# A change to a kernel

A Trainium2 kernel in raw Bass. Each change is traced through the code before it is run; then its result is given, and at the end why.

## The inputs

The reference program's inputs, by name, type and shape:

~~~text
x: float32 [4, 256, 256]
ctx_2048: float32 [4, 256, 256]
L0_ffn_gate_w: float32 [64, 256]
L0_ffn_e_bias: float32 [64]
L0_ffn_gate_proj: float32 [64, 176, 256]
L0_ffn_up_proj: float32 [64, 176, 256]
L0_ffn_down_proj: float32 [64, 256, 176]
L0_ffn_shared_gate_w: float32 [352, 256]
L0_ffn_shared_up_w: float32 [352, 256]
L0_ffn_shared_down_w: float32 [256, 352]
~~~

## The kernel

This version passes the check below. Parts that the changes do not touch are left out, as marked.

~~~python
import concourse.bass as bass
from concourse import mybir
from contextlib import ExitStack
def xattn_moe_kernel(
    nc: bass.Bass,
    x: bass.AP,
    ctx_kn: bass.AP,
    gate_kn: bass.AP,
    e_bias: bass.AP,
    w_gu: bass.AP,
    w_down: bass.AP,
    ws_gu: bass.AP,
    ws_down: bass.AP,
    xfw: bass.AP,
    planes: bass.AP,
    out: bass.AP,
):
    fp32, fp32r, bf16, fp16, i32 = mybir.dt.float32, mybir.dt.float32r, mybir.dt.bfloat16, mybir.dt.float16, mybir.dt.int32
    ALU = mybir.AluOpType
    ACT = mybir.ActivationFunctionType
    X = mybir.AxisListType.X
    P = 128
    T, H = x.shape
    BATCH = ctx_kn.shape[0]
    E = gate_kn.shape[1]
    I = w_down.shape[1]
    GU = 2 * I
    C = T // P
    CPB = C // BATCH
    HC = C // 2
    KB = H // P
    TOPK, NGROUP, TOPG = 8, 8, 4
    GSZ = E // NGROUP
    ROW = H + 2 * E
    LN_EPS, FP8_MAX, ACT_EPS, W_EPS, SCALE = 1e-5, 448.0, 1e-4, 1e-6, 2.5
    I0 = I // 2
    IS = ws_down.shape[0]
    SW = [min(P, IS - a) for a in range(0, IS, P)]
    NS = len(SW)
    TH = T // 2
    assert E & (E - 1) == 0
    assert I0 <= P and I % 2 == 0
    MAX_SLOTS = (T * TOPK + E * (P - 1)) // P
    R = 4
    LAST = 4
    CL = C // LAST
    BLOCK = 8
    QUADS = -(-MAX_SLOTS // R)
    AHEAD = R + 2
    COLS = max(R * QUADS + AHEAD, R * (QUADS + 1) + 3)
    HALF = 127.0 / 256.0
    ROUND = 1.5 * 2.0 ** 23
    ctx = ExitStack()
    with ctx:
        def sb(name, shape, dt=fp32):
            return ctx.enter_context(nc.sbuf_tensor(name, shape, dt))
        def sem(name):
            return ctx.enter_context(nc.semaphore(name))
# ... lines 59 to 69 left out
        xc = sb("xc", [P, C * H + BATCH * KB * H])
# ... lines 71 to 82 left out
        early = sb("early", [P, 3 * C * H])
# ... lines 84 to 99 left out
        early_c = sb("early_c", [P, 2 * C * H])
        cv = early_c[:, 0:C * H]
        cm = early_c[:, C * H:2 * C * H]
        att = sb("att", [P, 3, H])
        cq_flat = cq.rearrange("p a n -> p (a n)")
        HALF_C = BATCH * KB * H // 2
        early_t = sb("early_t", [P, 4 * H])
        xqT = early_t[:, :].bitcast(bf16).rearrange("p (c k t) -> p c k t", c=C, k=KB)
        x1 = sb("x1", [P, C, H])
# ... lines 109 to 141 left out
        oh_p = xc[:, 0:C * P * TOPK // 2].bitcast(fp16).rearrange("p (c q k) -> p c q k", c=C, k=TOPK)
        oh_s = early[:, 0:C * 8 * COLS // 2].bitcast(fp16).rearrange("p (c j k) -> p c j k", c=C, k=TOPK)
        oh_j_f = sb("oh_j_f", [P, C * COLS * TOPK // 2])
        oh_j = oh_j_f[:, :].bitcast(fp16).rearrange("p (c j k) -> p c j k", c=C, k=TOPK)
        slot_ge = sb("slot_ge", [E, COLS])
        used_ge = sb("used_ge", [E, E + 1])
        padv = sb("padv", [P, COLS])
        pad_at = sb("pad_at", [P, -(-COLS // R), R])
        idx_tab = sb("idx_tab", [P, COLS], i32)
# ... lines 151 to 158 left out
        s_silu = early[:, 3 * C * H - 2 * TH:3 * C * H].rearrange("p (b t) -> p b t", b=2)
        s_up = early_q[:, :].rearrange("p (b t) -> p b t", b=2)
        s_int = sb("s_int", [P, 2 * NS, TH])
        s_out = sb("s_out", [P, 2, H])
        fin = x1
        gu_ring = early_c[:, 0:R * KB * GU].rearrange("p (r n) -> p r n", r=R)
        d_ring = sb("d_ring", [I0, R, 2, H])
# ... lines 166 to 175 left out
        iT = early_c[0:I0, R * KB * GU:R * KB * GU + 4 * P].rearrange("p (b s t) -> p b s t", b=2, s=2)
        y = early_cq[:, :].rearrange("p (r h) -> p r h", r=R)
        RANKS = TOPK * H
        s_int_f = s_int[:, :, :].rearrange("p u t -> p (u t)")
        homes = [(early, 3), (xc, 2), (oh_j_f, 2), (s_int_f, 1)]
        back = [home[:, n * RANKS:(n + 1) * RANKS].rearrange("p (k h) -> p k h", k=TOPK) for home, count in homes for n in range(count)]
        bank = [ctx.enter_context(nc.psum_tensor(f"bank{b}", [P, 512], fp32)) for b in range(8)]
        XT, GB, IT, OB = bank[0:2], bank[2:4], bank[4:6], bank[6:8]
        ld_x = [sem(f"ld_x{h}") for h in range(2)]
        ld_c, ld_gate, ld_bias, ld_sh = (sem(n) for n in ("ld_c", "ld_gate", "ld_bias", "ld_sh"))
        cqs_ok, dqq_ok, qs_ok, qv_ok, cq2_ok = (sem(n) for n in ("cqs_ok", "dqq_ok", "qs_ok", "qv_ok", "cq2_ok"))
        made = sem("made")
        dve = sem("dve")
        ln_var, ln_std = sem("ln_var"), sem("ln_std")
        camax_ok, camaxT_ok, cmx_v, cmx_ok, cbc_ok = (sem(n) for n in ("camax_ok", "camaxT_ok", "cmx_v", "cmx_ok", "cbc_ok"))
        cv_ok, cm_ok, cq_ok, t_ok, tx_ok = (sem(n) for n in ("cv_ok", "cm_ok", "cq_ok", "t_ok", "tx_ok"))
# ... lines 192 to 194 left out
        ohs_ok, ohj_ok, ohp_ok = (sem(n) for n in ("ohs_ok", "ohj_ok", "ohp_ok"))
        tab_ps, ge_ok, slot_ps, regs_ok, tabs_ok = (sem(n) for n in ("tab_ps", "ge_ok", "slot_ps", "regs_ok", "tabs_ok"))
        rows_st, cw_ok, zero_ok = sem("rows_st"), sem("cw_ok"), sem("zero_ok")
        sh_fin_v = sem("sh_fin_v")
        sh_gu, sh_act, sh_up, sh_int, sh_out, sh_outc, sh_fin = (
            sem(n) for n in ("sh_gu", "sh_act", "sh_up", "sh_int", "sh_out", "sh_outc", "sh_fin"))
        row_in = [sem(f"row_in{r}") for r in range(R)]
        gu_in = [sem(f"gu_in{r}") for r in range(R)]
        d_in = [sem(f"d_in{r}") for r in range(R)]
# ... lines 204 to 209 left out
        rhi_ok, ghi_ok, glo_ok = sem("rhi_ok"), sem("ghi_ok"), sem("glo_ok")
        rT_ps, rT_ok, gu_ps, silu_ok, inter_ok, iT_ps, iT_ok, out_ps, y_ok = (
            sem(n) for n in ("rT_ps", "rT_ok", "gu_ps", "silu_ok", "inter_ok", "iT_ps", "iT_ok", "out_ps", "y_ok"))
# ... lines 213 to 215 left out
        def chunks(dram, cols=None):
            return dram[0:T, 0:(cols or dram.shape[1])].rearrange("(c p) h -> p c h", p=P)
        ATT_BUFFER = [0, 1, 2, 0, 1, 0, 1, 0]
        ATT_BANKS = [(4, 6), (5, 7), (0, 1)]
        ATT_AFTER = {c: max(d for d in range(c) if ATT_BUFFER[d] == ATT_BUFFER[c])
                     for c in range(C) if ATT_BUFFER[c] in ATT_BUFFER[:c]}
        MADE = 19
        def loop_over_quads(eng, quads, quad):
            with eng.Fori(0, QUADS, BLOCK) as first:
                with eng.If(first < quads):
                    with eng.Fori(first, first + BLOCK, 2) as pair:
                        for n in range(2):
                            i = (pair + n).with_bounds(min_val=0, max_val=QUADS - 1)
                            with eng.If(i < quads):
                                quad(i, n)
        def load_gu(eng, e, r):
            eng.dma_start(gu_ring[:, r, :], w_gu[bass.ds(e, 1), :, :].rearrange("a p n -> (a p) n")).then_inc(gu_in[r], 16)
        def load_down(eng, e, r):
            eng.dma_start(d_ring[:, r, :, :], w_down[bass.ds(e, 1), :, :].rearrange("a (s p) h -> p (a s) h", p=I0)).then_inc(d_in[r], 16)
        def quads_of(eng):
            return eng.value_load(sizes[0:1, 0:1], min_val=1, max_val=QUADS)
        SLOT_ROWS = [(0, COLS), (COLS, COLS), (2 * COLS, E + 1), (2 * COLS + E + 1, E + 1)]
        SHARED = ["u0", "u1", "u2", "d0", "u3", "d1", "u4", "d2", "u5", "d3", "d4", "d5", "d6", "d7"]
        ONE_HOTS_AT = {"u3": [0], "d1": [1, 2], "u4": [3, 4], "d2": [5, 6], "u5": [7]}
        def gather(pool, r):
            pool.wait_ge(rows_st, 48)
            pool.sem_inc(pool_go, 1)
            pool.indirect_dma_start(
                out=rows[:, r, :], out_offset=None, in_=xfw,
                in_offset=bass.IndirectOffsetOnAxis(ap=gidx[:, r:r + 1], axis=0),
                bounds_check=T + R * P - 1, oob_is_err=True).then_inc(row_in[r], 16)
        def add_chunk(pool, c):
            pool.wait_ge(sh_outc, c + 1)
            pool.tensor_tensor(fin[:, c, :], s_out[:, c % 2, :], x1[:, c, :], ALU.add).then_inc(sh_fin, 1)
        def vector_out(v, c):
            v.wait_ge(sh_out, c + 1)
            v.tensor_tensor(fin[:, c, :], OB[c % 2][:, 0:H], x1[:, c, :], ALU.add).then_inc(sh_fin_v, 1)
        def shared_out(act, c):
            act.wait_ge(sh_out, c + 1)
            if c >= 2:
                act.wait_ge(sh_fin, c - 1)
            act.activation(s_out[:, c % 2, :], OB[c % 2][:, 0:H], ACT.Copy).then_inc(sh_outc, 1)
        def rows_high(act, b):
            act.activation(r_hi[:, b, :, :], XT[b][:, 0:H].rearrange("p (k t) -> p k t", k=KB), ACT.Copy).then_inc(rhi_ok, 1)
        def number(eng, register):
            return eng.snap(register, min_val=0, max_val=E - 1)
        def four_registers(eng, name):
            return [eng.alloc_register(f"{name}{r}") for r in range(R)]
        def load_quad(eng, registers, quad, numbers_only=False):
            part = quad_tab[0:1, bass.ds(quad, 1), (1 if numbers_only else 0):2, :]
            eng.load(registers, part.rearrange("p q a r -> p (q a r)"))
        def weights_high(act, nth, b):
            act.activation(gu_hi[:, b:b + 1, :], gu_ring[:, bass.ds(nth % R, 1), :], ACT.Copy).then_inc(ghi_ok, 1)
        def weights_low(v, nth, b, count):
            v.wait_ge(ghi_ok, count)
            v.tensor_tensor(gu_lo[:, b:b + 1, :], gu_ring[:, bass.ds(nth % R, 1), :], gu_hi[:, b:b + 1, :].bitcast(fp32),
                            ALU.subtract).then_inc(glo_ok, 1)
        def rows_low(v, b, count):
            v.wait_ge(rhi_ok, count)
            v.tensor_tensor(r_lo[:, b, :, :], XT[b][:, 0:H].rearrange("p (k t) -> p k t", k=KB), r_hi[:, b, :, :].bitcast(fp32),
                            ALU.subtract).then_inc(rT_ok, 1)
        def copy_weight(v, e, r, place):
            v.tensor_copy(sidx[:, place:place + 1], rows[:, r, bass.ds(e + (H + E), 1)])
            v.tensor_copy(wcol[:, place:place + 1], rows[:, r, bass.ds(e + H, 1)]).then_inc(wcol_ok, 1)
        def combine(v, r, count):
            v.wait_ge(silu_ok, count)
            b = r % 2
            v.tensor_tensor(inter[:, b, :], silu[:, b, :], GB[b][:, I:GU], ALU.mult).then_inc(inter_ok, 1)
        def shared_gate(act, u):
            act.wait_ge(sh_gu, u + 1)
            if u >= 2:
                act.wait_ge(sh_int, u - 1)
            w = SW[u % NS]
            act.activation(s_silu[0:w, u % 2, :], bank[2 + 2 * (u % 2)][0:w, :], ACT.Silu).then_inc(sh_act, 1)
            act.activation(s_up[0:w, u % 2, :], bank[3 + 2 * (u % 2)][0:w, :], ACT.Copy).then_inc(sh_up, 1)
        @block.sync
        def _(sp):
# ... lines 293 to 309 left out
            def used_expert(n):
                return sp.value_load(used_tab[0:1, bass.ds(n, 1)], min_val=0, max_val=E - 1)
            def first_slot(n):
                return sp.value_load(first_tab[0:1, bass.ds(n, 1)], min_val=1, max_val=MAX_SLOTS)
            def announce(loaded, place, loads, there):
                sp.wait_ge(loaded[place], loads * 16)
                sp.sem_inc(there, 1)
# ... lines 317 to 337 left out
            with sp.Fori(0, E // R - 1) as i:
                with sp.If(i < rings):
                    e, first = used_expert(i * R + R), first_slot(i * R + 1)
                    for r in range(R):
                        e_next, first_next = used_expert(i * R + (R + r + 1)), first_slot(i * R + (r + 2))
                        sp.wait_ge(glo_ok, first_next)
                        load_gu(sp, e_next, (r + 1) % R)
                        announce(gu_in, r, i + 2, gu_there)
# ... lines 346 to 350 left out
            announce(d_in, R - 1, rings + 1, down_there)
            for r in range(R):
                sp.wait_ge(y_st[r], quads * 16 + 16)
            for c in range(C):
                sp.dma_start(back[c], planes[c * TOPK * P:(c + 1) * TOPK * P, :].rearrange("(p k) h -> p k h", k=TOPK)).then_inc(back_in[c], 16)
            for c in range(C):
                sp.wait_ge(y_sum, c + 1)
                sp.dma_start(out[c * P:(c + 1) * P, :], fin[:, c, :]).then_inc(done, 16)
            sp.wait_ge(done, 16 * C)
        @block.gpsimd
        def _(pool):
            steps = [0]
            def step(ins):
                steps[0] += 1
                ins.then_inc(made, 1)
            def cut(t, pattern, mult, op, fill):
                pool.affine_select(out=t, in_=t, compare_op=op, fill=fill, base=0, pattern=pattern,
                                   channel_multiplier=mult).then_inc(made, 1)
                steps[0] += 1
# ... lines 370 to 396 left out
            pool.wait_ge(made, MADE)
            for r in range(R):
                pool.dma_start(planes[TOPK * T + r * P:TOPK * T + (r + 1) * P, :], pad_row[:, r, 0:H]).then_inc(y_st[r], 16)
            pool.wait_ge(cv_ok, C * KB)
            pool.wait_ge(cm_ok, 1)
            pool.tensor_tensor(cv[:, 0:HALF_C], cv[:, 0:HALF_C], cm[:, 0:HALF_C], ALU.add).then_inc(cq_ok, 1)
            pool.wait_ge(cq_ok, 1)
            pool.tensor_tensor(cq_flat[:, 0:HALF_C], cv[:, 0:HALF_C], cm[:, 0:HALF_C], ALU.subtract).then_inc(cq_ok, 1)
            for c in range(C):
                pool.wait_ge(t_ok, KB * (c + 1))
                pool.tensor_tensor(att[:, ATT_BUFFER[c], :], att[:, ATT_BUFFER[c], :], x_sb[:, c, :], ALU.add).then_inc(tx_ok, 1)
            for what in SHARED[:-HC]:
                n = int(what[1])
                if what[0] == "u":
                    pool.wait_ge(sh_act, n + 1)
                    pool.wait_ge(sh_up, n + 1)
                    w = SW[n % NS]
                    pool.tensor_tensor(s_int[0:w, n, :], s_silu[0:w, n % 2, :], s_up[0:w, n % 2, :], ALU.mult).then_inc(sh_int, 1)
                else:
                    add_chunk(pool, n)
            for r in range(R):
                pool.wait_ge(gidx_ok, r + 1)
                gather(pool, r)
            for f in range(2):
                pool.wait_ge(gidx_ok, R + f + 1)
                gather(pool, f)
            quads = quads_of(pool)
            def quad(i, odd):
                for r in range(R):
                    pool.wait_ge(wcol_ok, i * R + (r + 3))
                    pool.wait_ge(gidx_ok, i * R + (r + AHEAD + 1))
                    gather(pool, (r + 2) % R)
                    pool.wait_ge(y_ok, i * R + (r + 1))
                    pool.sem_inc(pool_go, 1)
                    place = odd * R + r
                    pool.indirect_dma_start(
                        out=planes, out_offset=bass.IndirectOffsetOnAxis(ap=sidx[:, place:place + 1], axis=0),
                        in_=y[:, r, :], in_offset=None, bounds_check=TOPK * T + R * P - 1, oob_is_err=True).then_inc(y_st[r], 16)
            loop_over_quads(pool, quads, quad)
            for r in range(R):
                pool.wait_ge(row_in[r], quads * 16 + (32 if r < 2 else 16))
        @block.scalar
        def _(act):
# ... lines 440 to 452 left out
            def second_root(h):
                act.wait_ge(ln_var, 2 + h)
                act.activation(std[:, h * HC:(h + 1) * HC], var_e[:, h * HC:(h + 1) * HC], ACT.Sqrt).then_inc(ln_std, 1)
# ... lines 456 to 470 left out
            for h in range(2):
                for b in range(h * HC // 2, (h + 1) * HC // 2):
                    act.wait_ge(xfT_ps, b + 1)
                    act.activation(xfT[:, :, 2 * b * P:(2 * b + 2) * P].rearrange("p k (c t) -> p c k t", t=P),
                                   bank[b % 2][:, :].rearrange("p (c k t) -> p c k t", c=2, k=KB), ACT.Copy).then_inc(xfT_ok, 1)
                if h == 0:
                    second_root(1)
                act.wait_ge(logit_ps, h + 1)
                act.activation(scores[:, h * HC:(h + 1) * HC, :], bank[4 + h][:, 0:HC * E].rearrange(
                    "p (c e) -> p c e", c=HC), ACT.Sigmoid).then_inc(score_ok, 1)
            for what in SHARED[:-HC]:
                if what[0] == "u":
                    shared_gate(act, int(what[1]))
                else:
                    shared_out(act, int(what[1]))
                if what == "u3":
                    for h in range(2):
                        act.wait_ge(maskT_ps, h + 1)
                        act.activation(maskT[:, h * TH:(h + 1) * TH], bank[0][0:E, 0:TH], ACT.Copy).then_inc(maskT_ok, 1)
                for c in ONE_HOTS_AT.get(what, []):
                    act.wait_ge(ohs_ok, c + 1)
                    act.activation(oh_j[:, c, :, :], oh_s[:, c, :, :], ACT.Copy,
                                   scale=token1[:, c:c + 1]).then_inc(ohj_ok, 1)
            act.wait_ge(regs_ok, 1)
            quads = quads_of(act)
# ... lines 496 to 502 left out
            for f in range(2):
                act.wait_ge(rT_ps, f + 1)
                rows_high(act, f)
            act.wait_ge(gu_ps, 1)
            act.activation(silu[:, 0, :], GB[0][:, 0:I], ACT.Silu).then_inc(silu_ok, 1)
            nth = number(act, first_nths[2])
            act.wait_ge(gu_there, (nth & (E - 1)) + 1)
            weights_high(act, nth, 0)
            def quad(i, odd):
                for r in range(R):
                    act.wait_ge(iT_ps, i * R + (r + 1))
                    act.activation(iT[:, r % 2, :, :], IT[r % 2][0:I0, 0:2 * P].rearrange("p (s t) -> p s t", s=2),
                                   ACT.Copy).then_inc(iT_ok, 1)
                    act.wait_ge(rT_ps, i * R + (r + 3))
                    rows_high(act, r % 2)
                    nth = number(act, nths[r])
                    if r == R - 1:
                        load_quad(act, nths, i + 1, numbers_only=True)
                    act.wait_ge(gu_there, (nth & (E - 1)) + 1)
                    act.wait_ge(gu_ps, i * R + (r + 2))
                    act.activation(silu[:, (r + 1) % 2, :], GB[(r + 1) % 2][:, 0:I], ACT.Silu).then_inc(silu_ok, 1)
                    weights_high(act, nth, (r + 1) % 2)
                    act.wait_ge(y_st[r], i * 16 + 16)
                    act.wait_ge(out_ps, i * R + (r + 1))
                    place = odd * R + r
                    act.activation(y[:, r, :], OB[r % 2][:, 0:H], ACT.Copy, scale=wcol[:, place:place + 1]).then_inc(y_ok, 1)
            loop_over_quads(act, quads, quad)
        @block.vector
        def _(v):
            made_by = [0]
            def step(ins):
                made_by[0] += 1
                ins.then_inc(dve, 1)
            def settle():
                v.wait_ge(dve, made_by[0])
            def norm_stats(src, c0, c1):
                for c in range(c0, c1):
                    step(v.bn_stats(stats[:, c, :], src[:, c, :]))
                settle()
                for c in range(c0, c1):
                    step(v.bn_aggr(mv[:, c, :], stats[:, c, :]))
                settle()
                v.tensor_scalar(var_e[:, c0:c1], mv[:, c0:c1, 1], LN_EPS, None, ALU.add).then_inc(ln_var, 1)
            def norm_rstd(c0, c1, n):
                cs = slice(c0, c1)
                v.wait_ge(ln_var, n)
                v.wait_ge(ln_std, n)
                step(v.reciprocal(rstd[:, cs], std[:, cs]))
                settle()
                step(v.tensor_tensor(nt[:, cs], rstd[:, cs], rstd[:, cs], ALU.mult))
                settle()
                step(v.scalar_tensor_tensor(nt[:, cs], nt[:, cs], -0.5, var_e[:, cs], ALU.mult, ALU.mult))
                settle()
                step(v.scalar_tensor_tensor(rstd[:, cs], nt[:, cs], 1.5, rstd[:, cs], ALU.add, ALU.mult))
                settle()
            def normalise(dst, src, c):
                return v.tensor_scalar(dst[:, c, :], src[:, c, :], mv[:, c, 0:1], rstd[:, c:c + 1],
                                       ALU.subtract, ALU.mult)
            def magnitude(to, of):
                step(v.tensor_scalar(to.bitcast(i32), of.bitcast(i32), 0x7F800000, None, ALU.bitwise_and))
                settle()
                return v.tensor_scalar(to, to, 2.0 ** -6, 1.5 * 2.0 ** 20, ALU.max, ALU.mult)
            def scales(src, floor, mul, div, to):
                step(v.tensor_scalar(div[:, :], src, floor, None, ALU.max))
                settle()
                step(v.reciprocal(mul[:, :], div[:, :]))
                settle()
                v.tensor_scalar(mul[:, :], mul[:, :], FP8_MAX, None, ALU.mult).then_inc(to, 1)
                v.tensor_scalar(div[:, :], div[:, :], 1.0 / FP8_MAX, None, ALU.mult).then_inc(to, 1)
# ... lines 572 to 608 left out
            for h in range(2):
                es = slice(h * HC * H, (h + 1) * HC * H)
                if h == 1:
                    v.wait_ge(qv_ok, C * (KB - 1))
                step(magnitude(qm[:, es], qv[:, es]))
                if h == 0:
                    v.wait_ge(cv_ok, C * KB)
                    magnitude(cm, cv).then_inc(cm_ok, 1)
                settle()
                step(v.tensor_tensor(qv[:, es], qv[:, es], qm[:, es], ALU.add))
                settle()
                v.tensor_tensor(xq[:, h * HC:(h + 1) * HC, :].rearrange("p c n -> p (c n)"), qv[:, es], qm[:, es],
                                ALU.subtract).then_inc(xq_ok, 1)
            v.wait_ge(cm_ok, 1)
            step(v.tensor_tensor(cv[:, HALF_C:], cv[:, HALF_C:], cm[:, HALF_C:], ALU.add))
            settle()
            v.tensor_tensor(cq_flat[:, HALF_C:], cv[:, HALF_C:], cm[:, HALF_C:], ALU.subtract).then_inc(cq2_ok, 1)
            v.wait_ge(dqq_ok, CPB)
            def attend(c):
                v.wait_ge(att_ps, 2 * c + 2)
                v.wait_ge(tx_ok, c + 1)
                for n in range(KB):
                    cols = slice(n * P, (n + 1) * P)
                    ins = v.scalar_tensor_tensor(x1[:, c, cols], bank[ATT_BANKS[ATT_BUFFER[c]][1]][:, cols], dqq[:, c, 1, n:n + 1],
                                                 att[:, ATT_BUFFER[c], cols], ALU.mult, ALU.add)
                    if n == KB - 1:
                        ins.then_inc(att_used, 1)
                    else:
                        step(ins)
# ... lines 638 to 753 left out
            for c in range(C):
# ... lines 755 to 761 left out
                v.tensor_tensor(oh_p[:, c, :, :], posp_h[:, c, :].unsqueeze(1).to_broadcast([P, P, TOPK]),
                                iota_k[:, 0:P, :], ALU.is_equal).then_inc(ohp_ok, 1)
            quads = quads_of(v)
            experts, nths = four_registers(v, "v_expert"), four_registers(v, "v_nth")
            first_experts, first_nths = four_registers(v, "v_first_expert")[:2], four_registers(v, "v_first_nth")
            load_quad(v, experts + nths, 0)
            v.load(first_experts, slot_tab[0:1, :])
            v.load(first_nths, nth_tab[0:1, 0:R])
            v.wait_ge(tab_ps, 1)
            step(v.scalar_tensor_tensor(padv[:, :], bank[0][:, 0:COLS], 0.0,
                                        pad_at[:, :, :].rearrange("p q r -> p (q r)")[:, 0:COLS], ALU.is_equal, ALU.mult))
            settle()
            v.scalar_tensor_tensor(idx_tab[:, :], bank[0][:, 0:COLS], -1.0, padv[:, :], ALU.add, ALU.add).then_inc(tabs_ok, 1)
            v.wait_ge(tabs_ok, 1)
            for r in range(R):
                v.tensor_copy(gidx[:, r:r + 1], idx_tab[:, r:r + 1]).then_inc(gidx_ok, 1)
            for c in range(HC, C):
                vector_out(v, c)
                if c < HC + 2:
                    weights_low(v, number(v, first_nths[c - HC]), c - HC, c - HC + 1)
            for f in range(2):
                v.wait_ge(rT_ps, f + 1)
                rows_low(v, f, f + 1)
                copy_weight(v, number(v, first_experts[f]), f, f)
                v.tensor_copy(gidx[:, f:f + 1], idx_tab[:, R + f:R + f + 1]).then_inc(gidx_ok, 1)
            combine(v, 0, 1)
            weights_low(v, number(v, first_nths[2]), 0, 3)
            def quad(i, odd):
                for r in range(R):
                    g = (r + 2) % R
                    v.wait_ge(rT_ps, i * R + (r + 3))
                    rows_low(v, r % 2, i * R + (r + 3))
                    copy_weight(v, number(v, experts[r]), g, (odd * R + r + 2) % (2 * R))
                    combine(v, (r + 1) % R, i * R + (r + 2))
                    v.tensor_copy(gidx[:, g:g + 1], idx_tab[:, bass.ds(i * R + (r + AHEAD), 1)]).then_inc(gidx_ok, 1)
                    nth = number(v, nths[r])
                    if r == R - 1:
                        load_quad(v, experts + nths, i + 1)
                    weights_low(v, nth, (r + 1) % 2, i * R + (r + 4))
            loop_over_quads(v, quads, quad)
            v.wait_ge(sh_fin, HC)
            v.wait_ge(sh_fin_v, HC)
            for c in range(C):
                v.wait_ge(back_in[c], 16)
                step(v.tensor_tensor(back[c][:, 0:4, :], back[c][:, 0:4, :], back[c][:, 4:8, :], ALU.add))
                settle()
                step(v.tensor_tensor(back[c][:, 0:2, :], back[c][:, 0:2, :], back[c][:, 2:4, :], ALU.add))
                settle()
                step(v.tensor_tensor(back[c][:, 0, :], back[c][:, 0, :], back[c][:, 1, :], ALU.add))
                settle()
                v.tensor_tensor(fin[:, c, :], fin[:, c, :], back[c][:, 0, :], ALU.add).then_inc(y_sum, 1)
        @block.tensor
        def _(pe):
            pe.wait_ge(made, MADE)
# ... lines 816 to 825 left out
                ins.then_inc(xqT_ps, 1)
            for c in range(C):
                pe.wait_ge(xqT_ok, c // HC + 1)
                if c < HC:
                    pe.wait_ge(cq_ok, 2)
                else:
                    pe.wait_ge(cq2_ok, 1)
                if c in ATT_AFTER:
                    pe.wait_ge(att_used, ATT_AFTER[c] + 1)
                for k in range(KB):
                    pe.matmul(bank[ATT_BANKS[ATT_BUFFER[c]][k]][:, 0:H], xqT[:, c, k, :],
                              cq[:, (c // CPB) * KB + k, :], start=True, stop=True).then_inc(att_ps, 1)
            def turn_normalised(h):
                for c in range(h * HC, (h + 1) * HC):
                    pe.wait_ge(xf_ok, c + 1)
                    for k in range(KB):
                        at = ((c % 2) * KB + k) * P
                        ins = pe.transpose(bank[(c // 2) % 2][:, at:at + P], xf[:, c, k * P:(k + 1) * P], ident[:, :])
                    if c % 2:
                        ins.then_inc(xfT_ps, 1)
            def logits(h):
                pe.wait_ge(ld_gate, 16)
                for c in range(h * HC, (h + 1) * HC):
                    pe.wait_ge(xfT_ok, c // 2 + 1)
                    at = (c - h * HC) * E
                    for k in range(KB):
                        ins = pe.matmul(bank[4 + h][:, at:at + E], xfT[:, k, c * P:(c + 1) * P], gate_sb[:, k, :],
                                        start=(k == 0), stop=(k == KB - 1))
                ins.then_inc(logit_ps, 1)
            def shared_gate_up(u):
                h, s = u // NS, u % NS
                if u >= 2:
                    pe.wait_ge(sh_up, u - 1)
                    pe.wait_ge(sh_act, u - 1)
                elif u == 1:
                    pe.wait_ge(score_ok, 2)
                for which in range(2):
                    for k in range(KB):
                        at = which * IS + s * P
                        ins = pe.matmul(bank[2 + which + 2 * (u % 2)][0:SW[s], :], sgu_sb[:, k, at:at + SW[s]],
                                        xfT[:, k, h * TH:(h + 1) * TH], start=(k == 0), stop=(k == KB - 1))
                ins.then_inc(sh_gu, 1)
            def shared_down(c):
                h, at = c // HC, (c % HC) * P
                pe.wait_ge(sh_int, NS * (h + 1))
                if c >= HC + 2:
                    pe.wait_ge(sh_fin_v, c - HC - 1)
                elif c >= 2:
                    pe.wait_ge(sh_outc, c - 1)
                for s in range(NS):
                    ins = pe.matmul(OB[c % 2][:, 0:H], s_int[0:SW[s], h * NS + s, at:at + P], sd_sb[0:SW[s], s, :],
                                    start=(s == 0), stop=(s == NS - 1))
                ins.then_inc(sh_out, 1)
            def counts():
                pe.wait_ge(mask_ok, 2)
                for c in range(C):
                    for d in range(c + 1):
                        pe.matmul(bank[0][:, c * E:(c + 1) * E], (tri_bf if d == c else ones_bf)[:, :], mask_bf[:, d, :],
                                  start=(d == 0), stop=(d == c))
                for c in range(C):
                    ins = pe.matmul(bank[1][0:E, 0:1], mask_bf[:, c, :], ones_bf[:, 0:1], start=(c == 0), stop=(c == C - 1))
                ins.then_inc(cnt_ps, 1)
            def cumulate():
                pe.wait_ge(ntl_ok, 2)
                pe.matmul(bank[1][:, 0:2 * E], ntl_bf[:, :], trie_bf[:, :, :].rearrange("p a e -> p (a e)"), start=True, stop=True)
                pe.matmul(bank[1][0:E, 2 * E:2 * E + 2], trie_bf[:, 0, :], nh_bf[:, :], start=True, stop=True).then_inc(cum_ps, 1)
            def slot_experts():
                pe.wait_ge(ge_ok, 2)
                rows_of = ((ones_f[0:E, 0:1], slot_ge), (has[:, 0:1], slot_ge), (ones_f[0:E, 0:1], used_ge), (ntl[:, 0:1], used_ge))
                for (a, n), (weight, beyond) in zip(SLOT_ROWS, rows_of):
                    ins = pe.matmul(bank[1][0:1, a:a + n], weight, beyond[:, :], start=True, stop=True)
                ins.then_inc(slot_ps, 1)
            def ranks():
                for h in range(2):
                    if h == 0:
                        pe.wait_ge(rank_free, 1)
                    else:
                        pe.wait_ge(maskT_ok, 1)
                    for c in range(HC):
                        ins = pe.matmul(bank[0][0:E, c * P:(c + 1) * P], mask_bf[:, h * HC + c, :], ident_bf[:, :], start=True, stop=True)
                    ins.then_inc(maskT_ps, 1)
                pe.wait_ge(maskT_ok, 2)
                for c in range(C):
                    ins = pe.matmul(bank[0][:, c * E:(c + 1) * E], maskT[:, c * P:(c + 1) * P], trie_bf[:, 1, :], start=True, stop=True)
                ins.then_inc(rank_ps, 1)
            def places():
                pe.wait_ge(cw_ok, 2)
                for n in range(C * 8):
                    c = n // 8
                    if n % 8 == 0:
                        pe.wait_ge(ohj_ok, c + 1)
                        pe.wait_ge(ohp_ok, c + 1)
                    ins = pe.matmul(bank[0][:, 0:COLS], oh_p[:, c, :, n % 8], oh_j[:, c, :, n % 8], start=(n == 0), stop=(n == C * 8 - 1))
                ins.then_inc(tab_ps, 1)
            turn_normalised(0)
            logits(0)
            pe.wait_ge(ld_sh, 48)
            shared_gate_up(0)
            turn_normalised(1)
            logits(1)
            between = {"u2": [counts], "d0": [cumulate], "u3": [slot_experts, ranks], "d3": [places]}
            for what in SHARED[1:]:
                (shared_gate_up if what[0] == "u" else shared_down)(int(what[1]))
                for routing in between.get(what, []):
                    routing()
            def turn_rows(r, b):
                for k in range(KB):
                    ins = pe.transpose(XT[b][:, k * P:(k + 1) * P], rows[:, r, k * P:(k + 1) * P], ident[:, :])
                ins.then_inc(rT_ps, 1)
            def gate_up(b):
                parts = [(gu, r, k) for k in range(KB) for gu, r in ((gu_hi, r_hi), (gu_lo, r_hi), (gu_hi, r_lo))]
                for s, (gu, r, k) in enumerate(parts):
                    ins = pe.matmul(GB[b][:, 0:GU], r[:, b, k, :], gu[:, b, k * GU:(k + 1) * GU],
                                    start=(s == 0), stop=(s == len(parts) - 1))
                ins.then_inc(gu_ps, 1)
            pe.wait_ge(tabs_ok, 1)
            for f in range(2):
                pe.wait_ge(row_in[f], 16)
                turn_rows(f, f)
            pe.wait_ge(glo_ok, 1)
            pe.wait_ge(rT_ok, 1)
            gate_up(0)
            nths = four_registers(pe, "pe_nth")
            pe.load(nths, nth_tab[0:1, 0:R])
            quads = quads_of(pe)
            def quad(i, odd):
                for r in range(R):
                    b = r % 2
                    pe.wait_ge(row_in[(r + 2) % R], i * 16 + (16 if r + 2 < R else 32))
                    turn_rows((r + 2) % R, b)
                    pe.wait_ge(inter_ok, i * R + (r + 1))
                    for s in range(2):
                        ins = pe.transpose(IT[b][0:I0, s * P:(s + 1) * P], inter[:, b, s * I0:(s + 1) * I0], ident[:, :])
                    ins.then_inc(iT_ps, 1)
                    pe.wait_ge(glo_ok, i * R + (r + 2))
                    pe.wait_ge(rT_ok, i * R + (r + 2))
                    gate_up((r + 1) % 2)
                    nth = number(pe, nths[r])
                    place = bass.ds(nth % R, 1)
                    pe.wait_ge(down_there, (nth & (E - 1)) + 1)
                    if r == R - 1:
                        pe.load(nths, nth_tab[0:1, bass.ds(i * R + R, R)])
                    pe.wait_ge(iT_ok, i * R + (r + 1))
                    for s in range(2):
                        ins = pe.matmul(OB[b][:, 0:H], iT[:, b, s, :], d_ring[:, place, s, :], start=(s == 0), stop=(s == 1))
                    ins.then_inc(out_ps, 1)
            loop_over_quads(pe, quads, quad)
def kernel(x, ctx_2048, L0_ffn_gate_w, L0_ffn_e_bias, L0_ffn_gate_proj, L0_ffn_up_proj, L0_ffn_down_proj,
           L0_ffn_shared_gate_w, L0_ffn_shared_up_w, L0_ffn_shared_down_w):
    import numpy as np
    import concourse.bacc as bacc
    from concourse.bass_utils import run_bass_kernel_spmd
    def arr(a):
        return np.asarray(a)
    def by_half(w):
        return w.reshape(w.shape[0], w.shape[1] // 128, 128).transpose(2, 1, 0)
    def gate_up(gate, up):
        return by_half(np.concatenate([gate, up])).reshape(128, -1)
    xs = arr(x)
    b, s, h = xs.shape
    t = b * s
    gate_w = arr(L0_ffn_gate_w)
    e = gate_w.shape[0]
    down = arr(L0_ffn_down_proj)
    i = down.shape[2]
    host = {
        "x": xs.reshape(t, h),
        "ctx_kn": arr(ctx_2048).transpose(0, 2, 1),
        "gate_kn": gate_w.T,
        "e_bias": arr(L0_ffn_e_bias),
        "w_gu": np.stack([gate_up(g, u) for g, u in zip(arr(L0_ffn_gate_proj), arr(L0_ffn_up_proj))]),
        "w_down": down.transpose(0, 2, 1),
        "ws_gu": by_half(np.concatenate([arr(L0_ffn_shared_gate_w), arr(L0_ffn_shared_up_w)])),
        "ws_down": arr(L0_ffn_shared_down_w).T,
    }
    host = {k: np.ascontiguousarray(v) for k, v in host.items()}
    nc = bacc.Bacc("TRN2", target_bir_lowering=False, num_devices=1)
    fp32 = mybir.dt.float32
    ins = [nc.dram_tensor(k, v.shape, mybir.dt.from_np(v.dtype), kind="ExternalInput").ap() for k, v in host.items()]
    xfw = nc.dram_tensor("xfw", (t + 512, h + 2 * e), fp32).ap()
    planes = nc.dram_tensor("planes", (8 * t + 512, h), fp32).ap()
    out = nc.dram_tensor("out", (t, h), fp32, kind="ExternalOutput").ap()
    xattn_moe_kernel(nc, *ins, xfw, planes, out)
    r = run_bass_kernel_spmd(nc, [host], core_ids=[0])
    return r.results[0]["out"].reshape(b, s, h)
~~~

## The check

Each version is built for the chip and then run in the instruction-level simulator with its race detector on. The run must end, and the outputs must be finite and agree with the reference within bounds. A version can fail by a data race, a semaphore race, a deadlock, NaN or inf, wrong values, a read of memory that it has not written, or a refusal by the build. The simulator fills memory that was never written with NaN and refuses most reads of bytes that still belong to an earlier tile.

## Change 1, to the kernel above

~~~diff
--- before.py
+++ after.py
@@ -142,7 +142,7 @@
         oh_p = xc[:, 0:C * P * TOPK // 2].bitcast(fp16).rearrange("p (c q k) -> p c q k", c=C, k=TOPK)
         oh_s = early[:, 0:C * 8 * COLS // 2].bitcast(fp16).rearrange("p (c j k) -> p c j k", c=C, k=TOPK)
         oh_j_f = sb("oh_j_f", [P, C * COLS * TOPK // 2])
-        oh_j = oh_j_f[:, :].bitcast(fp16).rearrange("p (c j k) -> p c j k", c=C, k=TOPK)
+        oh_j = oh_j_f[:, :].bitcast(fp16).rearrange("p (c k j) -> p c k j", c=C, k=TOPK)
         slot_ge = sb("slot_ge", [E, COLS])
         used_ge = sb("used_ge", [E, E + 1])
         padv = sb("padv", [P, COLS])
@@ -159,7 +159,6 @@
         s_silu = early[:, 3 * C * H - 2 * TH:3 * C * H].rearrange("p (b t) -> p b t", b=2)
         s_up = early_q[:, :].rearrange("p (b t) -> p b t", b=2)
         s_int = sb("s_int", [P, 2 * NS, TH])
-        s_out = sb("s_out", [P, 2, H])
         fin = x1
         gu_ring = early_c[:, 0:R * KB * GU].rearrange("p (r n) -> p r n", r=R)
         d_ring = sb("d_ring", [I0, R, 2, H])
@@ -176,14 +175,13 @@
         iT = early_c[0:I0, R * KB * GU:R * KB * GU + 4 * P].rearrange("p (b s t) -> p b s t", b=2, s=2)
         y = early_cq[:, :].rearrange("p (r h) -> p r h", r=R)
         RANKS = TOPK * H
-        s_int_f = s_int[:, :, :].rearrange("p u t -> p (u t)")
-        homes = [(early, 3), (xc, 2), (oh_j_f, 2), (s_int_f, 1)]
+        homes = [(early, 3), (xc, 2), (oh_j_f, 2), (early_c, 1)]
         back = [home[:, n * RANKS:(n + 1) * RANKS].rearrange("p (k h) -> p k h", k=TOPK) for home, count in homes for n in range(count)]
         bank = [ctx.enter_context(nc.psum_tensor(f"bank{b}", [P, 512], fp32)) for b in range(8)]
         XT, GB, IT, OB = bank[0:2], bank[2:4], bank[4:6], bank[6:8]
         ld_x = [sem(f"ld_x{h}") for h in range(2)]
         ld_c, ld_gate, ld_bias, ld_sh = (sem(n) for n in ("ld_c", "ld_gate", "ld_bias", "ld_sh"))
-        cqs_ok, dqq_ok, qs_ok, qv_ok, cq2_ok = (sem(n) for n in ("cqs_ok", "dqq_ok", "qs_ok", "qv_ok", "cq2_ok"))
+        cqs_ok, dqq_ok, qs_ok, qv_ok = (sem(n) for n in ("cqs_ok", "dqq_ok", "qs_ok", "qv_ok"))
         made = sem("made")
         dve = sem("dve")
         ln_var, ln_std = sem("ln_var"), sem("ln_std")
@@ -196,8 +194,7 @@
         tab_ps, ge_ok, slot_ps, regs_ok, tabs_ok = (sem(n) for n in ("tab_ps", "ge_ok", "slot_ps", "regs_ok", "tabs_ok"))
         rows_st, cw_ok, zero_ok = sem("rows_st"), sem("cw_ok"), sem("zero_ok")
         sh_fin_v = sem("sh_fin_v")
-        sh_gu, sh_act, sh_up, sh_int, sh_out, sh_outc, sh_fin = (
-            sem(n) for n in ("sh_gu", "sh_act", "sh_up", "sh_int", "sh_out", "sh_outc", "sh_fin"))
+        sh_gu, sh_act, sh_up, sh_int, sh_out = (sem(n) for n in ("sh_gu", "sh_act", "sh_up", "sh_int", "sh_out"))
         row_in = [sem(f"row_in{r}") for r in range(R)]
         gu_in = [sem(f"gu_in{r}") for r in range(R)]
         d_in = [sem(f"d_in{r}") for r in range(R)]
@@ -235,8 +232,7 @@
         def quads_of(eng):
             return eng.value_load(sizes[0:1, 0:1], min_val=1, max_val=QUADS)
         SLOT_ROWS = [(0, COLS), (COLS, COLS), (2 * COLS, E + 1), (2 * COLS + E + 1, E + 1)]
-        SHARED = ["u0", "u1", "u2", "d0", "u3", "d1", "u4", "d2", "u5", "d3", "d4", "d5", "d6", "d7"]
-        ONE_HOTS_AT = {"u3": [0], "d1": [1, 2], "u4": [3, 4], "d2": [5, 6], "u5": [7]}
+        ONE_HOTS_AFTER = {3: range(0, 3), 4: range(3, C)}
         def gather(pool, r):
             pool.wait_ge(rows_st, 48)
             pool.sem_inc(pool_go, 1)
@@ -244,17 +240,9 @@
                 out=rows[:, r, :], out_offset=None, in_=xfw,
                 in_offset=bass.IndirectOffsetOnAxis(ap=gidx[:, r:r + 1], axis=0),
                 bounds_check=T + R * P - 1, oob_is_err=True).then_inc(row_in[r], 16)
-        def add_chunk(pool, c):
-            pool.wait_ge(sh_outc, c + 1)
-            pool.tensor_tensor(fin[:, c, :], s_out[:, c % 2, :], x1[:, c, :], ALU.add).then_inc(sh_fin, 1)
         def vector_out(v, c):
             v.wait_ge(sh_out, c + 1)
             v.tensor_tensor(fin[:, c, :], OB[c % 2][:, 0:H], x1[:, c, :], ALU.add).then_inc(sh_fin_v, 1)
-        def shared_out(act, c):
-            act.wait_ge(sh_out, c + 1)
-            if c >= 2:
-                act.wait_ge(sh_fin, c - 1)
-            act.activation(s_out[:, c % 2, :], OB[c % 2][:, 0:H], ACT.Copy).then_inc(sh_outc, 1)
         def rows_high(act, b):
             act.activation(r_hi[:, b, :, :], XT[b][:, 0:H].rearrange("p (k t) -> p k t", k=KB), ACT.Copy).then_inc(rhi_ok, 1)
         def number(eng, register):
@@ -397,29 +385,23 @@
             pool.wait_ge(made, MADE)
             for r in range(R):
                 pool.dma_start(planes[TOPK * T + r * P:TOPK * T + (r + 1) * P, :], pad_row[:, r, 0:H]).then_inc(y_st[r], 16)
-            pool.wait_ge(cv_ok, C * KB)
-            pool.wait_ge(cm_ok, 1)
-            pool.tensor_tensor(cv[:, 0:HALF_C], cv[:, 0:HALF_C], cm[:, 0:HALF_C], ALU.add).then_inc(cq_ok, 1)
-            pool.wait_ge(cq_ok, 1)
-            pool.tensor_tensor(cq_flat[:, 0:HALF_C], cv[:, 0:HALF_C], cm[:, 0:HALF_C], ALU.subtract).then_inc(cq_ok, 1)
             for c in range(C):
                 pool.wait_ge(t_ok, KB * (c + 1))
                 pool.tensor_tensor(att[:, ATT_BUFFER[c], :], att[:, ATT_BUFFER[c], :], x_sb[:, c, :], ALU.add).then_inc(tx_ok, 1)
-            for what in SHARED[:-HC]:
-                n = int(what[1])
-                if what[0] == "u":
-                    pool.wait_ge(sh_act, n + 1)
-                    pool.wait_ge(sh_up, n + 1)
-                    w = SW[n % NS]
-                    pool.tensor_tensor(s_int[0:w, n, :], s_silu[0:w, n % 2, :], s_up[0:w, n % 2, :], ALU.mult).then_inc(sh_int, 1)
-                else:
-                    add_chunk(pool, n)
+            def shared_product(u):
+                pool.wait_ge(sh_act, u + 1)
+                pool.wait_ge(sh_up, u + 1)
+                w = SW[u % NS]
+                pool.tensor_tensor(s_int[0:w, u, :], s_silu[0:w, u % 2, :], s_up[0:w, u % 2, :], ALU.mult).then_inc(sh_int, 1)
+            for u in range(2 * NS - 1):
+                shared_product(u)
             for r in range(R):
                 pool.wait_ge(gidx_ok, r + 1)
                 gather(pool, r)
             for f in range(2):
                 pool.wait_ge(gidx_ok, R + f + 1)
                 gather(pool, f)
+            shared_product(2 * NS - 1)
             quads = quads_of(pool)
             def quad(i, odd):
                 for r in range(R):
@@ -478,18 +460,15 @@
                 act.wait_ge(logit_ps, h + 1)
                 act.activation(scores[:, h * HC:(h + 1) * HC, :], bank[4 + h][:, 0:HC * E].rearrange(
                     "p (c e) -> p c e", c=HC), ACT.Sigmoid).then_inc(score_ok, 1)
-            for what in SHARED[:-HC]:
-                if what[0] == "u":
-                    shared_gate(act, int(what[1]))
-                else:
-                    shared_out(act, int(what[1]))
-                if what == "u3":
+            for u in range(2 * NS - 1):
+                shared_gate(act, u)
+                if u == NS:
                     for h in range(2):
                         act.wait_ge(maskT_ps, h + 1)
                         act.activation(maskT[:, h * TH:(h + 1) * TH], bank[0][0:E, 0:TH], ACT.Copy).then_inc(maskT_ok, 1)
-                for c in ONE_HOTS_AT.get(what, []):
+                for c in ONE_HOTS_AFTER.get(u, []):
                     act.wait_ge(ohs_ok, c + 1)
-                    act.activation(oh_j[:, c, :, :], oh_s[:, c, :, :], ACT.Copy,
+                    act.activation(oh_j[:, c, :, :], oh_s[:, c, :, :].rearrange("p j k -> p k j"), ACT.Copy,
                                    scale=token1[:, c:c + 1]).then_inc(ohj_ok, 1)
             act.wait_ge(regs_ok, 1)
             quads = quads_of(act)
@@ -503,6 +482,7 @@
             for f in range(2):
                 act.wait_ge(rT_ps, f + 1)
                 rows_high(act, f)
+            shared_gate(act, 2 * NS - 1)
             act.wait_ge(gu_ps, 1)
             act.activation(silu[:, 0, :], GB[0][:, 0:I], ACT.Silu).then_inc(silu_ok, 1)
             nth = number(act, first_nths[2])
@@ -620,9 +600,11 @@
                 v.tensor_tensor(xq[:, h * HC:(h + 1) * HC, :].rearrange("p c n -> p (c n)"), qv[:, es], qm[:, es],
                                 ALU.subtract).then_inc(xq_ok, 1)
             v.wait_ge(cm_ok, 1)
-            step(v.tensor_tensor(cv[:, HALF_C:], cv[:, HALF_C:], cm[:, HALF_C:], ALU.add))
-            settle()
-            v.tensor_tensor(cq_flat[:, HALF_C:], cv[:, HALF_C:], cm[:, HALF_C:], ALU.subtract).then_inc(cq2_ok, 1)
+            for h in range(2):
+                es = slice(h * HALF_C, (h + 1) * HALF_C)
+                step(v.tensor_tensor(cv[:, es], cv[:, es], cm[:, es], ALU.add))
+                settle()
+                v.tensor_tensor(cq_flat[:, es], cv[:, es], cm[:, es], ALU.subtract).then_inc(cq_ok, 1)
             v.wait_ge(dqq_ok, CPB)
             def attend(c):
                 v.wait_ge(att_ps, 2 * c + 2)
@@ -768,17 +750,15 @@
             v.load(first_experts, slot_tab[0:1, :])
             v.load(first_nths, nth_tab[0:1, 0:R])
             v.wait_ge(tab_ps, 1)
-            step(v.scalar_tensor_tensor(padv[:, :], bank[0][:, 0:COLS], 0.0,
+            step(v.scalar_tensor_tensor(padv[:, :], bank[6][:, 0:COLS], 0.0,
                                         pad_at[:, :, :].rearrange("p q r -> p (q r)")[:, 0:COLS], ALU.is_equal, ALU.mult))
             settle()
-            v.scalar_tensor_tensor(idx_tab[:, :], bank[0][:, 0:COLS], -1.0, padv[:, :], ALU.add, ALU.add).then_inc(tabs_ok, 1)
+            v.scalar_tensor_tensor(idx_tab[:, :], bank[6][:, 0:COLS], -1.0, padv[:, :], ALU.add, ALU.add).then_inc(tabs_ok, 1)
             v.wait_ge(tabs_ok, 1)
             for r in range(R):
                 v.tensor_copy(gidx[:, r:r + 1], idx_tab[:, r:r + 1]).then_inc(gidx_ok, 1)
-            for c in range(HC, C):
-                vector_out(v, c)
-                if c < HC + 2:
-                    weights_low(v, number(v, first_nths[c - HC]), c - HC, c - HC + 1)
+            for f in range(2):
+                weights_low(v, number(v, first_nths[f]), f, f + 1)
             for f in range(2):
                 v.wait_ge(rT_ps, f + 1)
                 rows_low(v, f, f + 1)
@@ -799,9 +779,8 @@
                         load_quad(v, experts + nths, i + 1)
                     weights_low(v, nth, (r + 1) % 2, i * R + (r + 4))
             loop_over_quads(v, quads, quad)
-            v.wait_ge(sh_fin, HC)
-            v.wait_ge(sh_fin_v, HC)
             for c in range(C):
+                vector_out(v, c)
                 v.wait_ge(back_in[c], 16)
                 step(v.tensor_tensor(back[c][:, 0:4, :], back[c][:, 0:4, :], back[c][:, 4:8, :], ALU.add))
                 settle()
@@ -809,6 +788,7 @@
                 settle()
                 step(v.tensor_tensor(back[c][:, 0, :], back[c][:, 0, :], back[c][:, 1, :], ALU.add))
                 settle()
+                v.wait_ge(sh_fin_v, c + 1)
                 v.tensor_tensor(fin[:, c, :], fin[:, c, :], back[c][:, 0, :], ALU.add).then_inc(y_sum, 1)
         @block.tensor
         def _(pe):
@@ -826,10 +806,7 @@
                 ins.then_inc(xqT_ps, 1)
             for c in range(C):
                 pe.wait_ge(xqT_ok, c // HC + 1)
-                if c < HC:
-                    pe.wait_ge(cq_ok, 2)
-                else:
-                    pe.wait_ge(cq2_ok, 1)
+                pe.wait_ge(cq_ok, c // HC + 1)
                 if c in ATT_AFTER:
                     pe.wait_ge(att_used, ATT_AFTER[c] + 1)
                 for k in range(KB):
@@ -868,10 +845,8 @@
             def shared_down(c):
                 h, at = c // HC, (c % HC) * P
                 pe.wait_ge(sh_int, NS * (h + 1))
-                if c >= HC + 2:
-                    pe.wait_ge(sh_fin_v, c - HC - 1)
-                elif c >= 2:
-                    pe.wait_ge(sh_outc, c - 1)
+                if c >= 2:
+                    pe.wait_ge(sh_fin_v, c - 1)
                 for s in range(NS):
                     ins = pe.matmul(OB[c % 2][:, 0:H], s_int[0:SW[s], h * NS + s, at:at + P], sd_sb[0:SW[s], s, :],
                                     start=(s == 0), stop=(s == NS - 1))
@@ -908,26 +883,31 @@
                 for c in range(C):
                     ins = pe.matmul(bank[0][:, c * E:(c + 1) * E], maskT[:, c * P:(c + 1) * P], trie_bf[:, 1, :], start=True, stop=True)
                 ins.then_inc(rank_ps, 1)
-            def places():
-                pe.wait_ge(cw_ok, 2)
-                for n in range(C * 8):
-                    c = n // 8
-                    if n % 8 == 0:
-                        pe.wait_ge(ohj_ok, c + 1)
-                        pe.wait_ge(ohp_ok, c + 1)
-                    ins = pe.matmul(bank[0][:, 0:COLS], oh_p[:, c, :, n % 8], oh_j[:, c, :, n % 8], start=(n == 0), stop=(n == C * 8 - 1))
-                ins.then_inc(tab_ps, 1)
+            def places(c):
+                pe.wait_ge(ohj_ok, c + 1)
+                pe.wait_ge(ohp_ok, c + 1)
+                for k in range(TOPK):
+                    ins = pe.matmul(bank[6][:, 0:COLS], oh_p[:, c, :, k], oh_j[:, c, k, :],
+                                    start=(c == 0 and k == 0), stop=(c == C - 1 and k == TOPK - 1))
+                if c == C - 1:
+                    ins.then_inc(tab_ps, 1)
             turn_normalised(0)
             logits(0)
             pe.wait_ge(ld_sh, 48)
             shared_gate_up(0)
             turn_normalised(1)
             logits(1)
-            between = {"u2": [counts], "d0": [cumulate], "u3": [slot_experts, ranks], "d3": [places]}
-            for what in SHARED[1:]:
-                (shared_gate_up if what[0] == "u" else shared_down)(int(what[1]))
-                for routing in between.get(what, []):
-                    routing()
+            for u in range(1, NS):
+                shared_gate_up(u)
+            counts()
+            cumulate()
+            shared_gate_up(NS)
+            slot_experts()
+            ranks()
+            shared_gate_up(NS + 1)
+            for c in range(C):
+                places(c)
+            shared_gate_up(NS + 2)
             def turn_rows(r, b):
                 for k in range(KB):
                     ins = pe.transpose(XT[b][:, k * P:(k + 1) * P], rows[:, r, k * P:(k + 1) * P], ident[:, :])
@@ -945,6 +925,8 @@
             pe.wait_ge(glo_ok, 1)
             pe.wait_ge(rT_ok, 1)
             gate_up(0)
+            pe.wait_ge(sh_act, 2 * NS)
+            pe.wait_ge(sh_up, 2 * NS)
             nths = four_registers(pe, "pe_nth")
             pe.load(nths, nth_tab[0:1, 0:R])
             quads = quads_of(pe)
@@ -970,6 +952,10 @@
                         ins = pe.matmul(OB[b][:, 0:H], iT[:, b, s, :], d_ring[:, place, s, :], start=(s == 0), stop=(s == 1))
                     ins.then_inc(out_ps, 1)
             loop_over_quads(pe, quads, quad)
+            pe.wait_ge(cw_ok, 2)
+            pe.wait_ge(y_ok, quads * R)
+            for c in range(C):
+                shared_down(c)
 def kernel(x, ctx_2048, L0_ffn_gate_w, L0_ffn_e_bias, L0_ffn_gate_proj, L0_ffn_up_proj, L0_ffn_down_proj,
            L0_ffn_shared_gate_w, L0_ffn_shared_up_w, L0_ffn_shared_down_w):
     import numpy as np
~~~

### Trace

1. Hunks in order.
- `oh_j` becomes `(c k j)`.
- `s_out` is removed. The eighth home moves from `s_int_f` to `(early_c, 1)`.
- `cq2_ok`, `sh_outc` and `sh_fin` go. `SHARED`, `ONE_HOTS_AT`, `add_chunk` and `shared_out` go; `ONE_HOTS_AFTER` is new.
- Pool loses the first half of the `cv`/`cm` work and the chunk adds. `shared_product(5)` moves behind the gathers.
- Scalar runs `shared_gate` 0 to 4, and gate 5 after `rows_high`.
- Vector does both `cq` halves, reads the table from bank 6, and runs `vector_out` for all chunks after the quads.
- Tensor: `cq_ok` waits change, `places(c)` goes to bank 6, `shared_gate_up(5)` follows it, new `sh_act`/`sh_up` waits precede the quads, and `shared_down` follows them.

2. Shapes. `ATT_BUFFER` has 8 entries, so C=8, T=1024 and TH=512. Two attention banks per chunk give KB=2 and H=256. The names u0 to u5 give NS=3. Counts fill `C * E` columns of one bank; with E=64, MAX_SLOTS=127, QUADS=32 and COLS=135. RANKS=2048.

3. `oh_j`: is the new order consistent? The destination `oh_j[:, c, :, :]` is [P, 8, 135], the source is rearranged "p j k -> p k j" to the same shape, and `places` reads `oh_j[:, c, k, :]`, [P, 135]. `oh_p[:, c, :, k]` has the same k. The only reader changed with the writer; values hold.

4. `places` group: first matmul (c=0, k=0) starts, last (7, 7) stops, 64 matmuls with no other bank 6 matmul between them. The Trainium skill says `first_mm` clears bits over the bank and later matmuls accumulate, so the sum is whole. Earlier bank 6 readers are Vector's `attend`, which precedes `ohp_ok` on Vector. The two table reads end in `tabs_ok`, and Tensor waits for it before any later OB[0] matmul. Closed.

5. Removal of `cw_ok` before `places`: bank 0 is no longer written there. The next bank 0 write is `turn_rows(0, 0)`, behind `tabs_ok`, which Vector raises after its own routing work. The printed lines do not show `cw_ok`'s increments, so no more can be said of them.

6. `cq`: Vector's trips h=0,1 add, settle, subtract, and raise `cq_ok` to 1 and 2. Tensor waits `c // HC + 1`: c=0..3 need 1, c=4..7 need 2. One engine increments, in order. `cv` readiness: Vector already waited for `cv_ok` and `cm_ok`. Good.

7. Deadlock over the moved u=5? Tensor's `shared_gate_up(5)` needs `sh_up` and `sh_act` at 4. It writes banks 4 and 5, last used by u=3. Scalar reaches gate 5 after `rows_high(1)`, which needs `rT_ps` 2, raised after Tensor has issued u=5. It also needs `sh_int` 4, reached by Pool's u=3. Pool's product 5 waits for `gidx_ok` 6, raised after `rT_ps` 2 and `rhi_ok` 2; neither needs product 5. Then Scalar's silu waits for `gu_ps` 1, and Tensor's `sh_act` 6 wait comes after `gate_up(0)`. No cycle.

8. Banks: `gate_up(0)` writes bank 2, last read by gate 4. It waits for `rT_ok` 1, whose chain passes `rhi_ok` 1, raised by Scalar behind gate 4; the Trainium skill calls that queue strict FIFO. `IT` writes to banks 4 and 5 come after `sh_act` and `sh_up` reach 6. Closed.

9. Tail on Tensor: `y_ok` at `quads * R` covers every OB read by Scalar. `shared_down(2)` waits `sh_fin_v` 1 and `shared_down(7)` waits 6, so each bank's prior reader finished. `sh_int` 6 covers s_int. Vector's `vector_out(c)` raises `sh_fin_v` to c+1, and the same engine waits for it before the final add. The loop has no cycle: SP's loads need only `y_st`. `fin` is `x1`, in place per element.

10. `back[7]` is now `early_c[:, 0:2048]`, while `gu_ring` is `early_c[:, 0:R * KB * GU]`. They overlap from column 0. What orders SP's DMA into it after the last ring reads? SP waits only `y_st[r]` at `quads * 16 + 16` in the printed lines before the eight loads.

11. Ring readers in the last quad, i=Q-1. Scalar at r=3 does `weights_high` before its y activation, so its read precedes `y_ok` 4Q, the scatter and `y_st[3]`. Vector at r=3 issues `combine`, the `gidx` copy, then `weights_low(v, nth, 0, 4Q + 3)`, which reads `gu_ring[:, bass.ds(nth % R, 1), :]`.

12. Does any wait lead from that read to SP? Tensor's last `glo_ok` wait is i*R+r+2 = 4Q+1. Pool's r=3 waits are `wcol_ok` 4Q+2 and `gidx_ok` 4Q+6; Vector raises both in r=3, before the `weights_low` in question. They cover r=2's `weights_low` (4Q+2), but not the one counted 4Q+3. Scalar's y waits for `out_ps` 4Q, which needs `inter_ok` 4Q, from r=2. So the last prefetch read has no follower among the printed waits; SP's `wait_ge(glo_ok, first_next)` concerns ring slots of used experts, not a trailing prefetch.

13. Overlap in columns: a ring slot takes 2*GU columns. With GU=256 all four slots lie inside 2048; with a larger GU, slots 0 and 1 at least begin there. Formerly the eighth home was s_int, whose last reader, the shared down matmul, fed `sh_out`; no ring bytes were involved. SP's lines just after its ring loop are left out and could hold a further wait; register_tables is left out too.

14. Other homes: early holds s_silu's u=5, read by Pool before its first quad, so before any scatter. iT reads finish before `out_ps`. Aliases of the left-out buffers with late u=5 stay unjudged.

15. Weighing: routing, banks and semaphore counts hold. The one open access is the DMA into `back[7]` against Vector's trailing `weights_low`. In time the scatter's DMA latency separates them, but no printed semaphore does, and a race detector going by ordering should report it. The forecast is a data race on `early_c`, with doubt over the unseen SP lines.

Verdict before the run: it fails with a data race (chance of passing: 36 in 100).

### Result

The version failed with a data race.

~~~text
RaceCondition: Single-core race (core 0)
WRITE(early) without proper synchronization with prior op READ(early) which is Pool instruction #41, but this WRITE is only synchronized with Pool instructions through #40. The current op is SDMA packets on HWDGE queue of SP (qSPDynamicHW) engines 0,1,2,3,4,5,6,7,8,9,10,11,12,13,14,15 (#86 on engine 0).
Prior Instruction I-532 :  PL TensorTensor wait:S[sh_up]>=5 out=[dt.float32@s_int_set+2048:[[3072, 128], [1, 512]]] in=[dt.float32@early_set+5120:[[6144, 128], [1, 512]], dt.float32@early_q_set:[[1024, 128], [1, 512]]] op=AluOpType.mult  update:S[sh_int]++1
Current Instruction I-448 :  SP DMACopy out=[dt.float32@early_set+4096:[[6144, 128], [1, 2048]]] in=[dt.float32@planes_set+524288:[[2048, 128], [1, 2048]]] queue=qSPDynamicHW mode=Copy oob_is_err=True cce_op=AluOpType.bypass single_packet=False ant_dge_precooked=True  update:S[back_in2]+=16
~~~

## Trying a fix

The write is SP's load of `back[2]`, `early` columns 4096 to 6143. The prior read is Pool instruction #41, `shared_product(4)`: it writes `s_int` at 2048 and reads `s_silu` at 5120. SP is ordered only through Pool #40. Moving every `shared_down` behind the quads set this off: its `sh_int` wait used to precede them. Step 14 infers completion from Pool's program order, but issuing a later scatter does not complete an earlier product, so `y_st` proves nothing about it. Product 5 reads column 5632 onwards and has the same gap. SP must wait for `sh_int` 6, directly before its loads. Steps 10 to 12 find the like gap at `back[7]`: Vector's last `weights_low` makes `glo_ok` 2 + 1 + 4 * quads, so SP must also wait for `quads * R + 3`.

~~~diff
--- before.py
+++ after.py
@@ -340,4 +340,6 @@
             for r in range(R):
                 sp.wait_ge(y_st[r], quads * 16 + 16)
+            sp.wait_ge(sh_int, 2 * NS)
+            sp.wait_ge(glo_ok, quads * R + 3)
             for c in range(C):
                 sp.dma_start(back[c], planes[c * TOPK * P:(c + 1) * TOPK * P, :].rearrange("(p k) h -> p k h", k=TOPK)).then_inc(back_in[c], 16)
~~~

Both product reads now precede every `back` load. `glo_ok` covers Vector's ring reads and, through `ghi_ok`, Scalar's. Neither wait can close a cycle: product 5 precedes Pool's quads, and the last `weights_low` needs none of the `back` loads. The count 4 * quads + 3 is reached exactly. What remains is an outstanding ring load, whose announcement is likely among SP's left-out lines, or another late user of a home in unseen code. Passing is more likely than not. Chance of passing: 77 in 100.

The patched version passed the check.

The run confirms that the two waits together satisfy the check. It does not prove the `glo_ok` wait, which no run tested alone, and the patched version was not run on a chip. The patch cures the fault and keeps the whole change. All eight loads wait, though `sh_int` concerns `back[2]` and `glo_ok` concerns `back[7]`. Waits directly before those two loads would also do. The forecast's ring announcement is a guess at left-out lines.

## Why change 1 failed

Completion of a Pool instruction holds back what waits on its semaphore, not the next Pool instruction, as the Trainium skill page on GPSIMD says; a DMA that Pool issues next does not stand for it. Before the change, "d4" waited on Tensor for all six products ahead of the quads, and the later matmuls led through `out_ps`, `y_ok` and the scatters to `y_st`.

On a chip no semaphore orders the pair, yet a long quad loop separates them; whether harm would follow is unclear, not run.

The trace in hindsight. The trace forecast a data race, but on another pair: it blamed `back[7]` on `early_c`.

Step 14 is false: "read by Pool before its first quad, so before any scatter" takes issue order for completion, and it considers only u=5. Step 15's "The one open access" is false: the `early` reads of u=4 and u=5 are open too.

Steps 10 to 12 recount correctly, and the gap they find is likely real. The failing run stopped at c=2 and did not show it, and the patched version closes it together with the first fault, so no run shows it alone. Step 13 left lines open.

To carry over. When a change moves or removes a wait on a Pool instruction's semaphore, look for another path from that instruction's completion to the next write of memory that it read; a later DMA issued by Pool does not supply one by issue order alone.
